# A change to a kernel

A Trainium2 kernel in Tile for eight cores. Each change is traced through the code before it is run; then its result is given, and at the end why.

## The inputs

From the reference program:

~~~python
kernel_name = 'mk_conv_preact_d2_conv_nchw384_ac6828'
~~~

The reference program's inputs, by name, type and shape, before any split over the cores:

~~~text
x: bfloat16 [4, 384, 64, 64]
L0_conv_ln_w: bfloat16 [384]
L0_conv_ln_b: bfloat16 [384]
L0_conv_in_proj_w: bfloat16 [1536, 384]
L0_conv_conv_w: bfloat16 [768, 1, 4]
L0_conv_conv_b: bfloat16 [768]
L0_conv_x_proj_w: bfloat16 [56, 768]
L0_conv_dt_w: bfloat16 [768, 24]
L0_conv_dt_b: bfloat16 [768]
L0_conv_A_log: bfloat16 [768, 16]
L0_conv_D: bfloat16 [768]
L0_conv_out_proj_w: bfloat16 [384, 768]
L1_conv_qkv_w: bfloat16 [1152, 384]
L1_conv_proj_w: bfloat16 [384, 384]
L1_conv_proj_b: bfloat16 [384]
~~~

## The kernel

This version passes the check below.

~~~python
from concourse import mybir
import concourse.bass as bass
from concourse.masks import make_identity
from concourse.libnrt import PhysicalAddress, get_dma_mask_from_physical, logical_to_physical_core_id
from concourse.mybir import AluOpType as Op, ActivationFunctionType as AF
BF, F16, F32 = mybir.dt.bfloat16, mybir.dt.float16, mybir.dt.float32
T = 512
NCH = 8
HALF = T // 2
GROUPS = [list(range(8))]
def input_shard_spec():
    return {
        "x": (("core_a", "core_b"), None, None, None),
        "L0_conv_dt_w": ("hbm", None),
        "L0_conv_dt_b": ("hbm",),
        "L0_conv_A_log": ("hbm", None),
        "L0_conv_D": ("hbm",),
    }
def kernel(tc, ins, outs):
    nc = tc.nc
    v, s, g, pe, sy = nc.vector, nc.scalar, nc.gpsimd, nc.tensor, nc.sync
    out = outs[0]
    xin = ins["x"]
    x_cl = xin[0].rearrange("c h w -> c (h w)")
    pid = sy.partition_id()
    half = pid % 2
    out_scr = nc.dram_tensor("out_scr", [4, 8, 128, 3, T], BF)
    c_scr = nc.dram_tensor("c_scr", [NCH, 16, T], F16)
    def csl(ap):
        return ap
    import contextlib
    es = contextlib.ExitStack()
    const = es.enter_context(tc.sbuf_pool(name="const", bufs=1))
    idb = const.tile([128, 128], BF, name="idb")
    idh = const.tile([128, 128], F16, name="idh")
    make_identity(nc, idb[:])
    make_identity(nc, idh[:])
    ones_h = const.tile([128, 128], F16, name="ones_h")
    g.memset(ones_h[:], 1.0)
    ones_f = const.tile([128, 128], F32, name="ones_f")
    g.memset(ones_f[:], 1.0)
    mh = const.tile([128, 1], F32, name="mh")
    g.memset(mh[:], -0.5)
    ind = const.tile([128, 3, 32], F32, name="ind")
    indT = const.tile([32, 3, 128], F32, name="indT")
    g.memset(ind[:], 1.0 / 12.0)
    g.memset(indT[:], 1.0)
    for i in range(3):
        g.affine_select(out=ind[:, i], in_=ind[:, i], compare_op=Op.is_ge, fill=0.0, base=128 * i, pattern=[[-12, 32]], channel_multiplier=1)
        g.affine_select(out=ind[:, i], in_=ind[:, i], compare_op=Op.is_ge, fill=0.0, base=11 - 128 * i, pattern=[[12, 32]], channel_multiplier=-1)
        g.affine_select(out=indT[:, i], in_=indT[:, i], compare_op=Op.is_ge, fill=0.0, base=128 * i, pattern=[[1, 128]], channel_multiplier=-12)
        g.affine_select(out=indT[:, i], in_=indT[:, i], compare_op=Op.is_ge, fill=0.0, base=11 - 128 * i, pattern=[[-1, 128]], channel_multiplier=12)
    x2 = const.tile([128, 3, NCH, HALF], F32, name="x2")
    yr_d = [nc.dram_tensor(f"yr{c}", [2, 128, 3, HALF], BF) for c in range(NCH)]
    st1 = const.tile([128, 3, NCH, 2], F32, name="st1")
    str_ = const.tile([128, 2, 6], F32, name="str_")
    opT = const.tile([128, 6, 384], BF, name="opT")
    qkT = const.tile([128, 3, 8, 2, 64], BF, name="qkT")
    vT = const.tile([128, 3, 384], BF, name="vT")
    pjT = const.tile([128, 3, 384], BF, name="pjT")
    pjb = const.tile([128, 3], F32, name="pjb")
    mamba = es.enter_context(contextlib.ExitStack())
    mc = mamba.enter_context(tc.sbuf_pool(name="mc", bufs=1))
    win = mc.tile([128, 3, 1152], F16, name="win")
    wbias = mc.tile([128, 9], F32, name="wbias")
    xpT = mc.tile([128, 6, 64], BF, name="xpT")
    dtT = mc.tile([24, 384], BF, name="dtT")
    cdg = mc.tile([128, 24, 128], BF, name="cdg")
    ddg = mc.tile([128, 3, 128], BF, name="ddg")
    cb = mc.tile([128, 6], F32, name="cb")
    dtb = mc.tile([128, 3], F32, name="dtb")
    Aneg = mc.tile([128, 3, 16], F32, name="Aneg")
    srep = mc.tile([128, 3, 128], F16, name="srep")
    gnp = mc.tile([128, 3, 3], F32, name="gnp")
    b0 = mc.tile([128, 1], F32, name="b0")
    halo = mc.tile([128, 6, 3], F16, name="halo")
    v.memset(halo[:], 0.0)
    carry = [mc.tile([128, 16], F32, name=f"carry{i}") for i in range(3)]
    with tc.sbuf_pool(name="ld", bufs=1) as ld, tc.psum_pool(name="ps0", bufs=2) as ps0:
        xk = ld.tile([128, 3, 4096], BF, name="xk")
        for q in range(4):
            for i in range(3):
                (sy if i != 1 else g).dma_start(out=xk[:, i, q * 1024:(q + 1) * 1024], in_=x_cl[i * 128:(i + 1) * 128, q * 1024:(q + 1) * 1024])
        wn = ld.tile([128, 9, 384], BF, name="wn")
        inw = ins["L0_conv_in_proj_w"]
        def rows3(dst, src):
            sy.dma_start(out=dst, in_=src.rearrange("(i p) c -> p i c", p=128))
        rows3(wn[:, 0:3], inw[bass.ds(half * 384, 384), :])
        rows3(wn[:, 3:6], inw[bass.ds(384 - half * 384, 384), :])
        rows3(wn[:, 6:9], inw[bass.ds(768 + half * 384, 384), :])
        xpn = ld.tile([56, 768], BF, name="xpn")
        xpw = ins["L0_conv_x_proj_w"]
        sy.dma_start(out=xpn[:, 0:384], in_=xpw[:, bass.ds(half * 384, 384)])
        sy.dma_start(out=xpn[:, 384:768], in_=xpw[:, bass.ds(384 - half * 384, 384)])
        dtn = ld.tile([128, 3, 24], BF, name="dtn")
        rows3(dtn[:], ins["L0_conv_dt_w"][:, :])
        smalls = ld.tile([128, 64], BF, name="smalls")
        cwn = ld.tile([128, 6, 4], BF, name="cwn")
        cw = ins["L0_conv_conv_w"].rearrange("d o k -> d (o k)")
        rows3(cwn[:, 0:3], cw[bass.ds(half * 384, 384), :])
        rows3(cwn[:, 3:6], cw[bass.ds(384 - half * 384, 384), :])
        def col(dst, src):
            sy.dma_start(out=dst, in_=src.rearrange("(i p) -> p i", p=128))
        cbv = ins["L0_conv_conv_b"]
        col(smalls[:, 0:3], cbv[bass.ds(half * 384, 384)])
        col(smalls[:, 3:6], cbv[bass.ds(384 - half * 384, 384)])
        col(smalls[:, 6:9], ins["L0_conv_dt_b"][:])
        col(smalls[:, 9:12], ins["L0_conv_D"][:])
        col(smalls[:, 12:15], ins["L0_conv_ln_w"][:])
        col(smalls[:, 15:18], ins["L0_conv_ln_b"][:])
        col(smalls[:, 18:21], ins["L1_conv_proj_b"][:])
        aln = ld.tile([128, 3, 16], BF, name="aln")
        rows3(aln[:], ins["L0_conv_A_log"][:, :])
        opn = ld.tile([128, 3, 768], BF, name="opn")
        rows3(opn[:], ins["L0_conv_out_proj_w"][:, :])
        qkn = ld.tile([128, 9, 384], BF, name="qkn")
        rows3(qkn[:], ins["L1_conv_qkv_w"][:, :])
        pjn = ld.tile([128, 3, 384], BF, name="pjn")
        rows3(pjn[:], ins["L1_conv_proj_w"][:, :])
        sm = ld.tile([128, 21], F32, name="sm")
        v.tensor_copy(sm[:], smalls[:, 0:21])
        v.tensor_copy(cb[:], smalls[:, 0:6])
        v.tensor_copy(dtb[:], smalls[:, 6:9])
        v.tensor_copy(pjb[:], smalls[:, 18:21])
        s.activation(Aneg[:], aln[:], AF.Exp)
        v.tensor_scalar(Aneg[:], Aneg[:], -1.0, None, Op.mult)
        wT = ld.tile([128, 3, 1152], BF, name="wT")
        for k in range(3):
            for j in range(3):
                pt = ps0.tile([128, 512], BF, name="pt")
                for q in range(3):
                    pe.transpose(pt[:, q * 128:(q + 1) * 128], wn[:, 3 * j + q, k * 128:(k + 1) * 128], idb[:])
                s.copy(wT[:, k, j * 384:(j + 1) * 384], pt[:, 0:384])
        lnrep = ld.tile([128, 3, 128], BF, name="lnrep")
        for k in range(3):
            v.tensor_scalar(lnrep[:, k], ones_h[:], sm[:, 12 + k:13 + k], None, Op.mult)
        meanb = ld.tile([128, 1152], F32, name="meanb")
        for j in range(3):
            pm = ps0.tile([128, 512], F32, name="pm")
            for k in range(3):
                pe.matmul(pm[:, 0:384], lnrep[:, k], wT[:, k, j * 384:(j + 1) * 384], start=(k == 0), stop=(k == 2))
            s.mul(meanb[:, j * 384:(j + 1) * 384], pm[:, 0:384], 1.0 / 384.0)
        wc = ld.tile([128, 3, 1152], F32, name="wc")
        for k in range(3):
            v.scalar_tensor_tensor(wc[:, k], wT[:, k], sm[:, 12 + k:13 + k], meanb[:], Op.mult, Op.subtract)
        pb = ps0.tile([128, 512], F32, name="pm")
        for j in range(9):
            for k in range(3):
                pe.matmul(pb[:, j:j + 1], wT[:, k, j * 128:(j + 1) * 128], smalls[:, 15 + k:16 + k], start=(k == 0), stop=(k == 2))
        v.tensor_copy(wbias[:], pb[:, 0:9])
        mv = ld.tile([128, 3, 2], F32, name="mv")
        for i in range(3):
            if i < 2:
                bs = ld.tile([128, 8, 6], F32, name=f"bs{i}")
                for q in range(8):
                    v.bn_stats(bs[:, q], xk[:, i, q * 512:(q + 1) * 512])
                v.bn_aggr(mv[:, i], bs[:].rearrange("p a b -> p (a b)"))
                msq = ld.tile([128, 1], F32, name=f"msq{i}")
                v.tensor_tensor(msq[:], mv[:, i, 0:1], mv[:, i, 0:1], Op.mult)
                v.tensor_tensor(mv[:, i, 1:2], mv[:, i, 1:2], msq[:], Op.add)
            else:
                junk = ld.tile([128, 1024], BF, name="junk")
                acc = ld.tile([128, 4, 2], F32, name="acc")
                for q in range(4):
                    s.activation(junk[:], xk[:, i, q * 1024:(q + 1) * 1024], AF.Copy, accum_out=acc[:, q, 0:1])
                    s.activation(junk[:], xk[:, i, q * 1024:(q + 1) * 1024], AF.Square, accum_out=acc[:, q, 1:2])
                v.tensor_reduce(out=mv[:, i], in_=acc[:].rearrange("p a b -> p b a"), axis=mybir.AxisListType.X, op=Op.add)
                v.tensor_scalar(mv[:, i], mv[:, i], 1.0 / 4096.0, None, Op.mult)
        def group_params(stat_list, dst, tagp):
            pg = ps0.tile([128, 512], F32, name="pm")
            for n, (i, ap) in enumerate(stat_list):
                pe.matmul(pg[0:32, 0:2], ind[:, i], ap, start=(n == 0), stop=(n == len(stat_list) - 1))
            gs = ld.tile([32, 4], F32, name=f"gs{tagp}")
            v.tensor_copy(gs[:, 0:2], pg[0:32, 0:2])
            v.tensor_tensor(gs[:, 2:3], gs[:, 0:1], gs[:, 0:1], Op.mult)
            v.tensor_tensor(gs[:, 1:2], gs[:, 1:2], gs[:, 2:3], Op.subtract)
            v.tensor_scalar(gs[:, 1:2], gs[:, 1:2], 1e-5, None, Op.add)
            g.tensor_tensor(gs[:, 1:2], gs[:, 1:2], mh[0:32, 0:1], Op.pow)
            v.scalar_tensor_tensor(gs[:, 2:3], gs[:, 0:1], -1.0, gs[:, 1:2], Op.mult, Op.mult)
            pg2 = ps0.tile([128, 512], F32, name="pm")
            for i in range(3):
                pe.matmul(pg2[:, 4 * i:4 * i + 3], indT[:, i], gs[:, 0:3], start=True, stop=True)
            v.tensor_copy(dst[:], pg2[:, 0:12].rearrange("p (i f) -> p i f", f=4)[:, :, 0:3])
        group_params([(i, mv[:, i]) for i in range(3)], gnp, "a")
        for k in range(3):
            v.tensor_scalar(win[:, k], wc[:, k], gnp[:, k, 1:2], None, Op.mult)
            v.tensor_scalar(srep[:, k], ones_h[:], gnp[:, k, 1:2], None, Op.mult)
        pb0 = ps0.tile([128, 512], F32, name="pm")
        for k in range(3):
            pe.matmul(pb0[:, 0:1], ones_f[:], gnp[:, k, 2:3], start=(k == 0), stop=(k == 2))
        v.tensor_scalar(b0[:], pb0[:, 0:1], 1.0 / 384.0, None, Op.mult)
        pt = ps0.tile([128, 512], BF, name="pt")
        for k in range(6):
            pe.transpose(pt[:, k * 64:k * 64 + 56], xpn[:, k * 128:(k + 1) * 128], idb[0:56, 0:56])
        v.memset(xpT[:], 0.0)
        ptv = pt[:, 0:384].rearrange("p (k e) -> p k e", e=64)
        v.tensor_copy(xpT[:, :, 0:24], ptv[:, :, 0:24])
        v.tensor_copy(xpT[:, :, 48:64], ptv[:, :, 24:40])
        v.tensor_copy(xpT[:, :, 32:48], ptv[:, :, 40:56])
        pt = ps0.tile([128, 512], BF, name="pt")
        for i in range(3):
            pe.transpose(pt[0:24, i * 128:(i + 1) * 128], dtn[:, i], idb[:])
        v.tensor_copy(dtT[:], pt[0:24, 0:384])
        g.tensor_tensor(cdg[:], idb[:].unsqueeze(1).to_broadcast([128, 24, 128]), cwn[:].rearrange("p j k -> p (j k)").unsqueeze(2).to_broadcast([128, 24, 128]), Op.mult)
        g.tensor_tensor(ddg[:], idb[:].unsqueeze(1).to_broadcast([128, 3, 128]), smalls[:, 9:12].unsqueeze(2).to_broadcast([128, 3, 128]), Op.mult)
        def later_weights():
            for k in range(6):
                pt = ps0.tile([128, 512], BF, name="pt")
                for o in range(3):
                    pe.transpose(pt[:, o * 128:(o + 1) * 128], opn[:, o, k * 128:(k + 1) * 128], idb[:])
                s.copy(opT[:, k], pt[:, 0:384])
            g.memset(qkT[:], 0.0)
            for k in range(3):
                for sec in range(3):
                    pt = ps0.tile([128, 512], BF, name="pt")
                    for o in range(3):
                        pe.transpose(pt[:, o * 128:(o + 1) * 128], qkn[:, 3 * sec + o, k * 128:(k + 1) * 128], idb[:])
                    if sec < 2:
                        s.copy(qkT[:, k, 4 * sec:4 * sec + 4, :, 0:48], pt[:, 0:384].rearrange("p (a b d) -> p a b d", a=4, b=2))
                    else:
                        s.copy(vT[:, k], pt[:, 0:384])
                pt = ps0.tile([128, 512], BF, name="pt")
                for o in range(3):
                    pe.transpose(pt[:, o * 128:(o + 1) * 128], pjn[:, o, k * 128:(k + 1) * 128], idb[:])
                s.copy(pjT[:, k], pt[:, 0:384])
        later_weights()
    wk = mamba.enter_context(tc.sbuf_pool(name="wk", bufs=2))
    psb = mamba.enter_context(tc.psum_pool(name="psb", bufs=3))
    psy = mamba.enter_context(tc.psum_pool(name="psy", bufs=2))
    psp = mamba.enter_context(tc.psum_pool(name="psp", bufs=3))
    for i in range(3):
        g.memset(carry[i][:], 0.0)
    cc = es.enter_context(tc.collective(
        replica_groups=GROUPS, shared_outs=[t[:] for t in yr_d] + [str_[:], out_scr[:]], sems=NCH + 1 + 4))
    SEM_ST = NCH
    SEM_OUT = NCH + 1
    def arms():
        for arm in tc.SwitchCoreId([mybir.EngineType.Pool], n=128):
            rank = arm.logical % 8
            base = arm.logical - rank
            def dst(r):
                phys = logical_to_physical_core_id(base + r, 0)
                pa = PhysicalAddress.from_phys(phys)
                return dict(pid=pa.pnc, routing_id=pa.rid, dma_engine_mask=get_dma_mask_from_physical(int(arm), phys))
            yield rank, dst
    state = {}
    def prologue(c):
        xc_in = wk.tile([128, 3, T], BF, name="xin")
        sy.dma_start(out=xc_in[:], in_=x_cl[:, c * T:(c + 1) * T].rearrange("(i p) t -> p i t", p=128))
        sq = wk.tile([128, 3, T], F16, name="scr", bufs=2)
        for k in range(3):
            s.activation(sq[:, k], xc_in[:, k], AF.Square, scale=gnp[:, k, 1:2], bias=gnp[:, k, 2:3])
        p1 = psp.tile([128, 4, 2], F32, name="pp")
        for tb in range(4):
            for k in range(3):
                pe.matmul(p1[:, tb, 0:1], xc_in[:, k, tb * 128:(tb + 1) * 128], srep[:, k, 0:1], start=(k == 0), stop=(k == 2))
            for k in range(3):
                pe.matmul(p1[:, tb, 1:2], sq[:, k, tb * 128:(tb + 1) * 128], ones_h[:, 0:1], start=(k == 0), stop=(k == 2))
        ls = wk.tile([128, 3, 4], F32, name="ls")
        v.tensor_scalar(ls[:, 0], p1[:, :, 0], 1.0 / 384.0, b0[:], Op.mult, Op.add)
        v.tensor_tensor(ls[:, 0], ls[:, 0], ls[:, 0], Op.mult)
        v.scalar_tensor_tensor(ls[:, 1], p1[:, :, 1], 1.0 / 384.0, ls[:, 0], Op.mult, Op.subtract)
        v.tensor_scalar(ls[:, 1], ls[:, 1], 1e-5, None, Op.add)
        g.tensor_tensor(ls[:, 2], ls[:, 1], mh[:].to_broadcast([128, 4]), Op.pow)
        rp = wk.tile([128, 2, 4, 2], F16, name="rp")
        rb = ls[:, 2].unsqueeze(2).to_broadcast([128, 4, 2])
        v.tensor_copy(rp[:, 0], rb)
        v.tensor_tensor(rp[:, 1], rb, rp[:, 0], Op.subtract)
        rdg = wk.tile([128, 8, 128], F16, name="rdg", bufs=1)
        v.tensor_tensor(
            rdg[:].rearrange("p n (a b) -> p n a b", b=2),
            idh[:].rearrange("p (a b) -> p a b", b=2).unsqueeze(1).to_broadcast([128, 8, 64, 2]),
            rp[:].rearrange("p e n b -> p (e n) b").unsqueeze(2).to_broadcast([128, 8, 64, 2]), Op.mult)
        rr = psp.tile([128, T], F32, name="pp")
        for tb in range(4):
            for e in range(2):
                pe.matmul(rr[:, tb * 128:(tb + 1) * 128], ones_h[:], rdg[:, 4 * e + tb], start=(e == 0), stop=(e == 1))
        xr = wk.tile([128, 3, T], F16, name="scr", bufs=2)
        for k in range(3):
            v.scalar_tensor_tensor(xr[:, k], xc_in[:, k], gnp[:, k, 0:1], rr[:], Op.subtract, Op.mult)
        xb = wk.tile([128, 6, T + 4], F16, name="xb", bufs=1)
        v.tensor_copy(xb[:, :, 0:3], halo[:])
        xco = wk.tile([128, 3, T], F16, name="xco")
        xcx = wk.tile([128, 3, T], F16, name="xcx", bufs=1)
        xc = [xco[:, k] for k in range(3)] + [xcx[:, k] for k in range(3)]
        sz = wk.tile([128, 3, T], F16, name="sz")
        for j in range(6):
            pp = psp.tile([128, T], F32, name="pp")
            for k in range(3):
                pe.matmul(pp[:], win[:, k, j * 128:(j + 1) * 128], xr[:, k], start=(k == 0), stop=(k == 2))
            s.activation(xb[:, j, 3:T + 3], pp[:], AF.Identity, bias=wbias[:, j:j + 1])
        v.tensor_copy(halo[:], xb[:, :, T:T + 3])
        for j in range(6):
            pp = psp.tile([128, T], F32, name="pp")
            for k in range(4):
                pe.matmul(pp[:], cdg[:, j * 4 + k], xb[:, j, k:k + T], start=(k == 0), stop=(k == 3))
            s.activation(xc[j], pp[:], AF.Silu, bias=cb[:, j:j + 1])
        for j in range(3):
            pp = psp.tile([128, T], F32, name="pp")
            for k in range(3):
                pe.matmul(pp[:], win[:, k, (6 + j) * 128:(7 + j) * 128], xr[:, k], start=(k == 0), stop=(k == 2))
            s.activation(sz[:, j], pp[:], AF.Silu, bias=wbias[:, 6 + j:7 + j])
        pp = psp.tile([128, T], F32, name="pp")
        for k in range(6):
            pe.matmul(pp[0:48], xpT[:, k, 0:48], xc[k], start=(k == 0), stop=(k == 5))
        dtr = wk.tile([24, T], F16, name="dtr")
        v.tensor_copy(dtr[:], pp[0:24])
        crow = wk.tile([48, T], F16, name="crow")
        s.copy(crow[32:48], pp[32:48])
        sy.dma_start(out=c_scr[c], in_=crow[32:48])
        Cb = []
        for ng in range(4):
            t_ = wk.tile([128, 4, T], F16, name=f"Cb{ng}", bufs=1)
            sy.dma_start(out=t_[:], in_=c_scr[c, 4 * ng:4 * ng + 4].unsqueeze(0).to_broadcast([128, 4, T]))
            Cb.append(t_)
        pp = psp.tile([128, T], F32, name="pp")
        for tb in range(4):
            for k in range(6):
                pe.matmul(pp[:, tb * 16:tb * 16 + 16], xc[k][:, tb * 128:(tb + 1) * 128], xpT[:, k, 48:64], start=(k == 0), stop=(k == 5))
        bt = wk.tile([128, 4, 16, 2], F16, name="bt")
        for tb in range(4):
            v.tensor_copy(bt[:, :, tb * 4:tb * 4 + 4], pp[:, tb * 16:tb * 16 + 16].rearrange("p (a n) -> p a n", a=4).unsqueeze(3).to_broadcast([128, 4, 4, 2]))
        dt = wk.tile([128, 3, T], F32, name="dt")
        for j in range(3):
            pp = psp.tile([128, T], F32, name="pp")
            pe.matmul(pp[:], dtT[:, j * 128:(j + 1) * 128], dtr[:], start=True, stop=True)
            s.activation(dt[:, j], pp[:], AF.Softplus, bias=dtb[:, j:j + 1])
        u = wk.tile([128, 3, T], BF, name="scr", bufs=2)
        g.tensor_tensor(u[:], dt[:], xco[:], Op.mult)
        uT = wk.tile([128, 4, 384], BF, name="uT")
        for h in range(2):
            pt = psp.tile([128, 2, 384], BF, name="pp")
            for q in range(2):
                for j in range(3):
                    tb = 2 * h + q
                    pe.transpose(pt[:, q, j * 128:(j + 1) * 128], u[:, j, tb * 128:(tb + 1) * 128], idb[:])
            s.copy(uT[:, 2 * h:2 * h + 2], pt[:])
        dg = []
        for ng in range(4):
            t_ = wk.tile([128, 16, 128], F16, name=f"dg{ng}", bufs=1)
            v.tensor_tensor(
                t_[:].rearrange("p n (a b) -> p n a b", b=2),
                idh[:].rearrange("p (a b) -> p a b", b=2).unsqueeze(1).to_broadcast([128, 16, 64, 2]),
                bt[:, ng].unsqueeze(2).to_broadcast([128, 16, 64, 2]), Op.mult)
            dg.append(t_)
        return dict(xc=xco, sz=sz, Cb=Cb, dt=dt, uT=uT, dg=dg)
    def scan(c, P, mid):
        yh = wk.tile([128, 2, 3, HALF], BF, name="yh")
        for i in range(3):
            if i == 1:
                mid()
            py = psy.tile([128, T], F32, name="py")
            pe.matmul(py[:], ddg[:, i], P["xc"][:, i], start=True, stop=False)
            for ng in range(4):
                h = wk.tile([128, 4, T], BF, name="h", bufs=3)
                for q in range(4):
                    n = ng * 4 + q
                    pb = psb.tile([128, T], F32, name="pb")
                    for tb in range(4):
                        pe.matmul(pb[:, tb * 128:(tb + 1) * 128], P["uT"][:, tb, i * 128:(i + 1) * 128], P["dg"][ng][:, tb * 4 + q], start=True, stop=True)
                    a = wk.tile([128, T], F32, name="a", bufs=6)
                    s.activation(a[:], P["dt"][:, i], AF.Exp, scale=Aneg[:, i, n:n + 1])
                    v.tensor_tensor_scan(h[:, q], a[:], pb[:], carry[i][:, n:n + 1], Op.mult, Op.add)
                g.tensor_copy(carry[i][:, ng * 4:ng * 4 + 4], h[:, :, T - 1])
                hc = wk.tile([128, 4, T], BF, name="hc", bufs=2)
                g.tensor_tensor(hc[:], h[:], P["Cb"][ng][:], Op.mult)
                for q in range(4):
                    pe.matmul(py[:], idb[:], hc[:, q], start=False, stop=(ng == 3 and q == 3))
            v.tensor_tensor(yh[:, :, i], py[:].rearrange("p (h t) -> p h t", h=2), P["sz"][:, i].rearrange("p (h t) -> p h t", h=2), Op.mult)
        for rank, dst in arms():
            b, gg = rank // 2, rank % 2
            for o in range(2):
                cc.remote_dma(yr_d[c][gg], yh[:, o], remote_sem=cc.sems[c], **dst(2 * b + o))
        cc.wait_inc(cc.sems[c], 32, acquire=[yr_d[c][:]])
    def outproj(c):
        yr = wk.tile([128, 2, 3, HALF], BF, name="yr", bufs=1)
        sy.dma_start(out=yr[:], in_=yr_d[c][:].rearrange("g p i t -> p g i t"))
        xo = wk.tile([128, 3, HALF], BF, name="xo", bufs=1)
        sy.dma_start(out=xo[:], in_=x_cl[:, c * T:(c + 1) * T][:, bass.ds(half * HALF, HALF)].rearrange("(i p) t -> p i t", p=128))
        for o in range(3):
            pp = psp.tile([128, T], F32, name="pp")
            for k in range(6):
                pe.matmul(pp[:, 0:HALF], opT[:, k, o * 128:(o + 1) * 128], yr[:, k // 3, k % 3], start=(k == 0), stop=(k == 5))
            v.scalar_tensor_tensor(x2[:, o, c], pp[:, 0:HALF], 1.0, xo[:, o], Op.mult, Op.add, accum_out=st1[:, o, c, 0:1])
            jk = wk.tile([128, HALF], BF, name="jk")
            s.activation(jk[:], x2[:, o, c], AF.Square, accum_out=st1[:, o, c, 1:2])
    P = prologue(0)
    for c in range(NCH):
        nxt = {}
        def mid():
            if c + 1 < NCH:
                nxt["p"] = prologue(c + 1)
            if c >= 1:
                outproj(c - 1)
        scan(c, P, mid)
        P = nxt.get("p")
    outproj(NCH - 1)
    mamba.close()
    tp = es.enter_context(tc.sbuf_pool(name="tp", bufs=2))
    t1 = es.enter_context(tc.sbuf_pool(name="t1", bufs=1))
    pq = es.enter_context(tc.psum_pool(name="pq", bufs=2))
    st2 = t1.tile([128, 6], F32, name="st2")
    v.tensor_reduce(out=st2[:].rearrange("p (i f) -> p i f", f=2), in_=st1[:].rearrange("p i c f -> p i f c"), axis=mybir.AxisListType.X, op=Op.add)
    for rank, dst in arms():
        b, gg = rank // 2, rank % 2
        for o in range(2):
            cc.remote_dma(str_[:, gg], st2[:], remote_sem=cc.sems[SEM_ST], **dst(2 * b + o))
    cc.wait_inc(cc.sems[SEM_ST], 32, acquire=[str_[:]])
    pg = pq.tile([128, 512], F32, name="pa")
    for n in range(6):
        i, gg = n // 2, n % 2
        pe.matmul(pg[0:32, 0:2], ind[:, i], str_[:, gg, 2 * i:2 * i + 2], start=(n == 0), stop=(n == 5))
    gs = t1.tile([32, 4], F32, name="gs")
    v.tensor_scalar(gs[:, 0:2], pg[0:32, 0:2], 1.0 / 4096.0, None, Op.mult)
    v.tensor_tensor(gs[:, 2:3], gs[:, 0:1], gs[:, 0:1], Op.mult)
    v.tensor_tensor(gs[:, 1:2], gs[:, 1:2], gs[:, 2:3], Op.subtract)
    v.tensor_scalar(gs[:, 1:2], gs[:, 1:2], 1e-5, None, Op.add)
    g.tensor_tensor(gs[:, 1:2], gs[:, 1:2], mh[0:32, 0:1], Op.pow)
    v.scalar_tensor_tensor(gs[:, 2:3], gs[:, 0:1], -1.0, gs[:, 1:2], Op.mult, Op.mult)
    pg2 = pq.tile([128, 512], F32, name="pa")
    for i in range(3):
        pe.matmul(pg2[:, 4 * i:4 * i + 3], indT[:, i], gs[:, 0:3], start=True, stop=True)
    gn2 = t1.tile([128, 3, 3], F32, name="gn2")
    v.tensor_copy(gn2[:], pg2[:, 0:12].rearrange("p (i f) -> p i f", f=4)[:, :, 0:3])
    x2n = t1.tile([128, 3, 4, T], F16, name="x2n")
    scale = 48 ** -0.5
    for pc in range(4):
        for k in range(3):
            v.tensor_scalar(x2n[:, k, pc].rearrange("p (a t) -> p a t", a=2), x2[:, k, 2 * pc:2 * pc + 2], gn2[:, k, 0:1], gn2[:, k, 1:2], Op.subtract, Op.mult)
        qk = tp.tile([128, 8, T], F16, name="qk")
        for m in range(8):
            pp = pq.tile([128, 512], F32, name="pa")
            for k in range(3):
                pe.matmul(pp[:], qkT[:, k, m].rearrange("p a b -> p (a b)"), x2n[:, k, pc], start=(k == 0), stop=(k == 2))
            (s.copy if m % 2 == 0 else v.tensor_copy)(qk[:, m], pp[:])
        on = tp.tile([128, 3, T], F16, name="on")
        for tt in range(4):
            tsl = slice(tt * 128, (tt + 1) * 128)
            pv = pq.tile([128, 512], F32, name="pa")
            for k in range(3):
                pe.matmul(pv[:, 0:384], x2n[:, k, pc, tsl], vT[:, k], start=(k == 0), stop=(k == 2))
            va = tp.tile([128, 8, 48], F16, name="va")
            s.copy(va[:].rearrange("p a b -> p (a b)"), pv[:, 0:384])
            mx = tp.tile([128, 2, 4], F32, name="mx")
            sc = tp.tile([128, 2, 4, 64], F32, name="sc")
            for par in range(2):
                ps = pq.tile([128, 4, 64], F32, name=f"psc{par}")
                r0 = par * 64
                for a in range(4):
                    for e in range(2):
                        cs = slice(tt * 128 + e * 64, tt * 128 + e * 64 + 64)
                        pe.matmul(ps[e * 64:(e + 1) * 64, a], qk[r0:r0 + 48, a, cs], qk[r0:r0 + 48, 4 + a, cs], start=True, stop=True)
                v.tensor_reduce(out=mx[:, par], in_=ps[:], axis=mybir.AxisListType.X, op=Op.max)
                v.tensor_tensor(sc[:, par], ps[:], mx[:, par].unsqueeze(2).to_broadcast([128, 4, 64]), Op.subtract)
            pr = tp.tile([128, 2, 4, 64], F16, name="pr")
            s.activation(pr[:], sc[:], AF.Exp, scale=scale)
            sums = tp.tile([128, 2, 4], F32, name="sums")
            v.tensor_reduce(out=sums[:], in_=pr[:], axis=mybir.AxisListType.X, op=Op.add)
            v.reciprocal(sums[:], sums[:])
            ptp = pq.tile([128, 2, 2, 128], F16, name="pa")
            for par in range(2):
                for ah in range(2):
                    pe.transpose(ptp[:, par, ah], pr[:, par, 2 * ah:2 * ah + 2].rearrange("p a b -> p (a b)"), idh[:])
            pT = tp.tile([128, 2, 2, 2, 64], F16, name="pT")
            for e in range(2):
                for hh in range(2):
                    (v.tensor_copy if hh == 0 else s.copy)(pT[e * 64:(e + 1) * 64, :, :, hh], ptp[hh * 64:(hh + 1) * 64, :, :, e * 64:(e + 1) * 64])
            ob = tp.tile([128, 8, 48], F16, name="ob")
            for e in range(2):
                po = pq.tile([128, 8, 48], F32, name=f"psc{e}")
                rs = slice(e * 64, (e + 1) * 64)
                for par in range(2):
                    for a in range(4):
                        pe.matmul(po[rs, 2 * a + par], pT[rs, par, a // 2, a % 2], va[rs, 2 * a + par], start=True, stop=True)
                v.tensor_tensor(ob[rs].rearrange("p (a b) d -> p a b d", b=2), po[rs].rearrange("p (a b) d -> p a b d", b=2), sums[rs].rearrange("p b a -> p a b").unsqueeze(3).to_broadcast([64, 4, 2, 48]), Op.mult)
            pot = pq.tile([128, 3, 128], F16, name="pa")
            obf = ob[:].rearrange("p a b -> p (a b)")
            for k in range(3):
                pe.transpose(pot[:, k], obf[:, k * 128:(k + 1) * 128], idh[:])
            s.copy(on[:, :, tsl], pot[:])
        ot = tp.tile([128, 3, T], BF, name="ot")
        for o in range(3):
            pp = pq.tile([128, 512], F32, name="pa")
            for k in range(3):
                pe.matmul(pp[:], pjT[:, k, o * 128:(o + 1) * 128], on[:, k], start=(k == 0), stop=(k == 2))
            v.scalar_tensor_tensor(ot[:, o], pp[:], pjb[:, o:o + 1], x2[:, o, 2 * pc:2 * pc + 2].rearrange("p a t -> p (a t)"), Op.add, Op.add)
        inc = cc.remote_dma_broadcast_einops(out_scr[pc], ot[:], remote_sem=cc.sems[SEM_OUT + pc], repeat="R p i t -> S R p i t")
        cc.wait_inc(cc.sems[SEM_OUT + pc], inc, acquire=[out_scr[pc]])
        for b in range(4):
            ov = out[b].rearrange("(i p) h w -> p i (h w)", p=128).rearrange("p i (c h t) -> p i c h t", c=NCH, h=2)
            for gg in range(2):
                for i in range(3):
                    (sy if gg == 0 else nc.scalar).dma_start(
                        out=ov[:, i, 2 * pc:2 * pc + 2, gg],
                        in_=out_scr[pc, 2 * b + gg, :, i].rearrange("p (c t) -> p c t", c=2))
    es.close()
~~~

## The check

Each version is built for the chip and then run in the instruction-level simulator with its race detector on. The run must end, and the outputs must be finite and agree with the reference within bounds. A version can fail by a data race, a semaphore race, a deadlock, NaN or inf, wrong values, a read of memory that it has not written, or a refusal by the build. The simulator fills memory that was never written with NaN and refuses most reads of bytes that still belong to an earlier tile. Tile gives a tile its slot at its first write; tiles of one tag take their slots in the order in which the code first writes them, while other ready work may be reordered; a deadlock over slots is found when the kernel is built. The race detector takes semaphore waits and drains, with what follows from them, as order. Queue order serves between TensorE's matmuls and transposes, except in the row-tile case below; on another engine it does not order a compute instruction's write after an earlier compute instruction's read, whatever the distance. It also counts as data races, when nothing orders them, two engines on one PSUM bank and 32-partition quadrant, reads included; two matmuls from different row tiles of one tiling mode into one bank and quadrant; and two Pool instructions in which different Q7 cores both read or both write the same 16 partitions, the cores being counted from each operand's start partition. A wait on an engine's compute instruction covers its earlier compute instructions. Most reads of SBUF or PSUM bytes last written under another tensor's name are refused, padding included.

## Change 1, to the kernel above

~~~diff
--- before.py
+++ after.py
@@ -243,25 +243,36 @@
                 pa = PhysicalAddress.from_phys(phys)
                 return dict(pid=pa.pnc, routing_id=pa.rid, dma_engine_mask=get_dma_mask_from_physical(int(arm), phys))
             yield rank, dst
-    state = {}
-    def prologue(c):
-        xc_in = wk.tile([128, 3, T], BF, name="xin")
-        sy.dma_start(out=xc_in[:], in_=x_cl[:, c * T:(c + 1) * T].rearrange("(i p) t -> p i t", p=128))
+    ENG = mybir.EngineType
+    NA = 4
+    NB = 2
+    def prologue(c, R):
+        xin = wk.tile([128, 3, T], BF, name="xin")
+        sy.dma_start(out=xin[:], in_=x_cl[:, c * T:(c + 1) * T].rearrange("(i p) t -> p i t", p=128))
+        yield
+        yield
         sq = wk.tile([128, 3, T], F16, name="scr", bufs=2)
         for k in range(3):
-            s.activation(sq[:, k], xc_in[:, k], AF.Square, scale=gnp[:, k, 1:2], bias=gnp[:, k, 2:3])
+            s.activation(sq[:, k], xin[:, k], AF.Square, scale=gnp[:, k, 1:2], bias=gnp[:, k, 2:3])
+            yield
+        yield
         p1 = psp.tile([128, 4, 2], F32, name="pp")
         for tb in range(4):
             for k in range(3):
-                pe.matmul(p1[:, tb, 0:1], xc_in[:, k, tb * 128:(tb + 1) * 128], srep[:, k, 0:1], start=(k == 0), stop=(k == 2))
+                pe.matmul(p1[:, tb, 0:1], xin[:, k, tb * 128:(tb + 1) * 128], srep[:, k, 0:1], start=(k == 0), stop=(k == 2))
             for k in range(3):
                 pe.matmul(p1[:, tb, 1:2], sq[:, k, tb * 128:(tb + 1) * 128], ones_h[:, 0:1], start=(k == 0), stop=(k == 2))
+            if tb % 2:
+                yield
+        yield
         ls = wk.tile([128, 3, 4], F32, name="ls")
         v.tensor_scalar(ls[:, 0], p1[:, :, 0], 1.0 / 384.0, b0[:], Op.mult, Op.add)
         v.tensor_tensor(ls[:, 0], ls[:, 0], ls[:, 0], Op.mult)
         v.scalar_tensor_tensor(ls[:, 1], p1[:, :, 1], 1.0 / 384.0, ls[:, 0], Op.mult, Op.subtract)
         v.tensor_scalar(ls[:, 1], ls[:, 1], 1e-5, None, Op.add)
         g.tensor_tensor(ls[:, 2], ls[:, 1], mh[:].to_broadcast([128, 4]), Op.pow)
+        for _ in range(5):
+            yield
         rp = wk.tile([128, 2, 4, 2], F16, name="rp")
         rb = ls[:, 2].unsqueeze(2).to_broadcast([128, 4, 2])
         v.tensor_copy(rp[:, 0], rb)
@@ -271,41 +282,49 @@
             rdg[:].rearrange("p n (a b) -> p n a b", b=2),
             idh[:].rearrange("p (a b) -> p a b", b=2).unsqueeze(1).to_broadcast([128, 8, 64, 2]),
             rp[:].rearrange("p e n b -> p (e n) b").unsqueeze(2).to_broadcast([128, 8, 64, 2]), Op.mult)
+        yield
         rr = psp.tile([128, T], F32, name="pp")
         for tb in range(4):
             for e in range(2):
                 pe.matmul(rr[:, tb * 128:(tb + 1) * 128], ones_h[:], rdg[:, 4 * e + tb], start=(e == 0), stop=(e == 1))
+        yield
         xr = wk.tile([128, 3, T], F16, name="scr", bufs=2)
         for k in range(3):
-            v.scalar_tensor_tensor(xr[:, k], xc_in[:, k], gnp[:, k, 0:1], rr[:], Op.subtract, Op.mult)
+            v.scalar_tensor_tensor(xr[:, k], xin[:, k], gnp[:, k, 0:1], rr[:], Op.subtract, Op.mult)
+            yield
         xb = wk.tile([128, 6, T + 4], F16, name="xb", bufs=1)
-        v.tensor_copy(xb[:, :, 0:3], halo[:])
+        g.tensor_copy(xb[:, :, 0:3], halo[:])
+        for j in range(6):
+            pp = psp.tile([128, T], F32, name="pp")
+            for k in range(3):
+                pe.matmul(pp[:], win[:, k, j * 128:(j + 1) * 128], xr[:, k], start=(k == 0), stop=(k == 2))
+            s.activation(xb[:, j, 3:T + 3], pp[:], AF.Identity, bias=wbias[:, j:j + 1])
+            yield
+        g.tensor_copy(halo[:], xb[:, :, T:T + 3])
         xco = wk.tile([128, 3, T], F16, name="xco")
         xcx = wk.tile([128, 3, T], F16, name="xcx", bufs=1)
         xc = [xco[:, k] for k in range(3)] + [xcx[:, k] for k in range(3)]
         sz = wk.tile([128, 3, T], F16, name="sz")
-        for j in range(6):
-            pp = psp.tile([128, T], F32, name="pp")
-            for k in range(3):
-                pe.matmul(pp[:], win[:, k, j * 128:(j + 1) * 128], xr[:, k], start=(k == 0), stop=(k == 2))
-            s.activation(xb[:, j, 3:T + 3], pp[:], AF.Identity, bias=wbias[:, j:j + 1])
-        v.tensor_copy(halo[:], xb[:, :, T:T + 3])
+        R["hold"] = True
         for j in range(6):
             pp = psp.tile([128, T], F32, name="pp")
             for k in range(4):
                 pe.matmul(pp[:], cdg[:, j * 4 + k], xb[:, j, k:k + T], start=(k == 0), stop=(k == 3))
             s.activation(xc[j], pp[:], AF.Silu, bias=cb[:, j:j + 1])
+            yield
         for j in range(3):
             pp = psp.tile([128, T], F32, name="pp")
             for k in range(3):
                 pe.matmul(pp[:], win[:, k, (6 + j) * 128:(7 + j) * 128], xr[:, k], start=(k == 0), stop=(k == 2))
             s.activation(sz[:, j], pp[:], AF.Silu, bias=wbias[:, 6 + j:7 + j])
+            yield
+        R["hold"] = False
         pp = psp.tile([128, T], F32, name="pp")
         for k in range(6):
             pe.matmul(pp[0:48], xpT[:, k, 0:48], xc[k], start=(k == 0), stop=(k == 5))
-        dtr = wk.tile([24, T], F16, name="dtr")
-        v.tensor_copy(dtr[:], pp[0:24])
-        crow = wk.tile([48, T], F16, name="crow")
+        dtr = wk.tile([24, T], F16, name="dtr", bufs=1)
+        s.copy(dtr[:], pp[0:24])
+        crow = wk.tile([48, T], F16, name="crow", bufs=1)
         s.copy(crow[32:48], pp[32:48])
         sy.dma_start(out=c_scr[c], in_=crow[32:48])
         Cb = []
@@ -313,20 +332,31 @@
             t_ = wk.tile([128, 4, T], F16, name=f"Cb{ng}", bufs=1)
             sy.dma_start(out=t_[:], in_=c_scr[c, 4 * ng:4 * ng + 4].unsqueeze(0).to_broadcast([128, 4, T]))
             Cb.append(t_)
+        yield
+        dt = wk.tile([128, 3, T], F32, name="dt")
+        R["hold"] = True
+        for j in range(3):
+            pp = psp.tile([128, T], F32, name="pp")
+            pe.matmul(pp[:], dtT[:, j * 128:(j + 1) * 128], dtr[:], start=True, stop=True)
+            s.activation(dt[:, j], pp[:], AF.Softplus, bias=dtb[:, j:j + 1])
+        R["hold"] = False
+        R["dt"] = dt
+        yield
         pp = psp.tile([128, T], F32, name="pp")
         for tb in range(4):
             for k in range(6):
                 pe.matmul(pp[:, tb * 16:tb * 16 + 16], xc[k][:, tb * 128:(tb + 1) * 128], xpT[:, k, 48:64], start=(k == 0), stop=(k == 5))
+            if tb % 2:
+                yield
         bt = wk.tile([128, 4, 16, 2], F16, name="bt")
         for tb in range(4):
             v.tensor_copy(bt[:, :, tb * 4:tb * 4 + 4], pp[:, tb * 16:tb * 16 + 16].rearrange("p (a n) -> p a n", a=4).unsqueeze(3).to_broadcast([128, 4, 4, 2]))
-        dt = wk.tile([128, 3, T], F32, name="dt")
+        R.update(xc=xco, sz=sz, Cb=Cb, bt=bt, dg=[None] * 4)
+        u = wk.tile([128, 3, T], BF, name="scr", bufs=2)
         for j in range(3):
-            pp = psp.tile([128, T], F32, name="pp")
-            pe.matmul(pp[:], dtT[:, j * 128:(j + 1) * 128], dtr[:], start=True, stop=True)
-            s.activation(dt[:, j], pp[:], AF.Softplus, bias=dtb[:, j:j + 1])
-        u = wk.tile([128, 3, T], BF, name="scr", bufs=2)
-        g.tensor_tensor(u[:], dt[:], xco[:], Op.mult)
+            g.tensor_tensor(u[:, j], dt[:, j], xco[:, j], Op.mult)
+        for _ in range(5):
+            yield
         uT = wk.tile([128, 4, 384], BF, name="uT")
         for h in range(2):
             pt = psp.tile([128, 2, 384], BF, name="pp")
@@ -335,66 +365,136 @@
                     tb = 2 * h + q
                     pe.transpose(pt[:, q, j * 128:(j + 1) * 128], u[:, j, tb * 128:(tb + 1) * 128], idb[:])
             s.copy(uT[:, 2 * h:2 * h + 2], pt[:])
-        dg = []
-        for ng in range(4):
-            t_ = wk.tile([128, 16, 128], F16, name=f"dg{ng}", bufs=1)
-            v.tensor_tensor(
-                t_[:].rearrange("p n (a b) -> p n a b", b=2),
-                idh[:].rearrange("p (a b) -> p a b", b=2).unsqueeze(1).to_broadcast([128, 16, 64, 2]),
-                bt[:, ng].unsqueeze(2).to_broadcast([128, 16, 64, 2]), Op.mult)
-            dg.append(t_)
-        return dict(xc=xco, sz=sz, Cb=Cb, dt=dt, uT=uT, dg=dg)
-    def scan(c, P, mid):
-        yh = wk.tile([128, 2, 3, HALF], BF, name="yh")
-        for i in range(3):
-            if i == 1:
-                mid()
-            py = psy.tile([128, T], F32, name="py")
-            pe.matmul(py[:], ddg[:, i], P["xc"][:, i], start=True, stop=False)
-            for ng in range(4):
-                h = wk.tile([128, 4, T], BF, name="h", bufs=3)
-                for q in range(4):
-                    n = ng * 4 + q
-                    pb = psb.tile([128, T], F32, name="pb")
-                    for tb in range(4):
-                        pe.matmul(pb[:, tb * 128:(tb + 1) * 128], P["uT"][:, tb, i * 128:(i + 1) * 128], P["dg"][ng][:, tb * 4 + q], start=True, stop=True)
-                    a = wk.tile([128, T], F32, name="a", bufs=6)
-                    s.activation(a[:], P["dt"][:, i], AF.Exp, scale=Aneg[:, i, n:n + 1])
-                    v.tensor_tensor_scan(h[:, q], a[:], pb[:], carry[i][:, n:n + 1], Op.mult, Op.add)
-                g.tensor_copy(carry[i][:, ng * 4:ng * 4 + 4], h[:, :, T - 1])
-                hc = wk.tile([128, 4, T], BF, name="hc", bufs=2)
-                g.tensor_tensor(hc[:], h[:], P["Cb"][ng][:], Op.mult)
-                for q in range(4):
-                    pe.matmul(py[:], idb[:], hc[:, q], start=False, stop=(ng == 3 and q == 3))
-            v.tensor_tensor(yh[:, :, i], py[:].rearrange("p (h t) -> p h t", h=2), P["sz"][:, i].rearrange("p (h t) -> p h t", h=2), Op.mult)
+            yield
+        R["uT"] = uT
+    def build_dg(R, ng):
+        t_ = wk.tile([128, 16, 128], F16, name=f"dg{ng}", bufs=1)
+        v.tensor_tensor(
+            t_[:].rearrange("p n (a b) -> p n a b", b=2),
+            idh[:].rearrange("p (a b) -> p a b", b=2).unsqueeze(1).to_broadcast([128, 16, 64, 2]),
+            R["bt"][:, ng].unsqueeze(2).to_broadcast([128, 16, 64, 2]), Op.mult)
+        R["dg"][ng] = t_
+    def outproj(c):
+        yr = wk.tile([128, 2, 3, HALF], BF, name="yr", bufs=1)
+        sy.dma_start(out=yr[:], in_=yr_d[c][:].rearrange("g p i t -> p g i t"))
+        xo = wk.tile([128, 3, HALF], BF, name="xo", bufs=1)
+        sy.dma_start(out=xo[:], in_=x_cl[:, c * T:(c + 1) * T][:, bass.ds(half * HALF, HALF)].rearrange("(i p) t -> p i t", p=128))
+        for _ in range(4):
+            yield
+        for o in range(3):
+            pp = psp.tile([128, T], F32, name="pp")
+            for k in range(6):
+                pe.matmul(pp[:, 0:HALF], opT[:, k, o * 128:(o + 1) * 128], yr[:, k // 3, k % 3], start=(k == 0), stop=(k == 5))
+            yield
+            v.scalar_tensor_tensor(x2[:, o, c], pp[:, 0:HALF], 1.0, xo[:, o], Op.mult, Op.add, accum_out=st1[:, o, c, 0:1])
+            yield
+            jk = wk.tile([128, HALF], BF, name="jk")
+            s.activation(jk[:], x2[:, o, c], AF.Square, accum_out=st1[:, o, c, 1:2])
+            yield
+    def send_y(c, yh):
         for rank, dst in arms():
             b, gg = rank // 2, rank % 2
             for o in range(2):
                 cc.remote_dma(yr_d[c][gg], yh[:, o], remote_sem=cc.sems[c], **dst(2 * b + o))
         cc.wait_inc(cc.sems[c], 32, acquire=[yr_d[c][:]])
-    def outproj(c):
-        yr = wk.tile([128, 2, 3, HALF], BF, name="yr", bufs=1)
-        sy.dma_start(out=yr[:], in_=yr_d[c][:].rearrange("g p i t -> p g i t"))
-        xo = wk.tile([128, 3, HALF], BF, name="xo", bufs=1)
-        sy.dma_start(out=xo[:], in_=x_cl[:, c * T:(c + 1) * T][:, bass.ds(half * HALF, HALF)].rearrange("(i p) t -> p i t", p=128))
-        for o in range(3):
-            pp = psp.tile([128, T], F32, name="pp")
-            for k in range(6):
-                pe.matmul(pp[:, 0:HALF], opT[:, k, o * 128:(o + 1) * 128], yr[:, k // 3, k % 3], start=(k == 0), stop=(k == 5))
-            v.scalar_tensor_tensor(x2[:, o, c], pp[:, 0:HALF], 1.0, xo[:, o], Op.mult, Op.add, accum_out=st1[:, o, c, 0:1])
-            jk = wk.tile([128, HALF], BF, name="jk")
-            s.activation(jk[:], x2[:, o, c], AF.Square, accum_out=st1[:, o, c, 1:2])
-    P = prologue(0)
-    for c in range(NCH):
-        nxt = {}
-        def mid():
-            if c + 1 < NCH:
-                nxt["p"] = prologue(c + 1)
-            if c >= 1:
-                outproj(c - 1)
-        scan(c, P, mid)
-        P = nxt.get("p")
-    outproj(NCH - 1)
+    steps = [(c, i, n) for c in range(NCH) for i in range(3) for n in range(16)]
+    NS = len(steps)
+    Rs = [dict(hold=False) for _ in range(NCH)]
+    abuf, bbuf, hbuf, hcb, pyb, yhb = {}, {}, {}, {}, {}, {}
+    def emit_a(t):
+        c, i, n = steps[t]
+        a = wk.tile([128, T], F32, name="a", bufs=11)
+        s.activation(a[:], Rs[c]["dt"][:, i], AF.Exp, scale=Aneg[:, i, n:n + 1])
+        abuf[t] = a
+    def emit_b(t):
+        c, i, n = steps[t]
+        R = Rs[c]
+        pb = psb.tile([128, T], F32, name="pb")
+        for tb in range(4):
+            pe.matmul(pb[:, tb * 128:(tb + 1) * 128], R["uT"][:, tb, i * 128:(i + 1) * 128], R["dg"][n // 4][:, tb * 4 + n % 4], start=True, stop=True)
+        bbuf[t] = pb
+    def emit_scan(t):
+        c, i, n = steps[t]
+        if n % 4 == 0:
+            hbuf[t // 4] = wk.tile([128, 4, T], BF, name="h", bufs=3)
+        h = hbuf[t // 4]
+        v.tensor_tensor_scan(h[:, n % 4], abuf.pop(t)[:], bbuf.pop(t)[:], carry[i][:, n:n + 1], Op.mult, Op.add)
+        if n % 4 == 3:
+            ng = n // 4
+            hc = wk.tile([128, 4, T], BF, name="hc", bufs=3)
+            g.tensor_copy(carry[i][:, ng * 4:ng * 4 + 4], h[:, :, T - 1])
+            g.tensor_tensor(hc[:], h[:], Rs[c]["Cb"][ng][:], Op.mult)
+            hcb[t // 4] = hc
+    def emit_y(grp):
+        c, i, n = steps[4 * grp]
+        if n == 0:
+            pyb[c, i] = psy.tile([128, T], F32, name="py")
+            pe.matmul(pyb[c, i][:], ddg[:, i], Rs[c]["xc"][:, i], start=True, stop=False)
+        hc = hcb.pop(grp)
+        for q in range(4):
+            pe.matmul(pyb[c, i][:], idb[:], hc[:, q], start=False, stop=(n == 12 and q == 3))
+    def emit_yh(c, i):
+        if i == 0:
+            yhb[c] = wk.tile([128, 2, 3, HALF], BF, name="yh")
+        v.tensor_tensor(yhb[c][:, :, i], pyb.pop((c, i))[:].rearrange("p (h t) -> p h t", h=2), Rs[c]["sz"][:, i].rearrange("p (h t) -> p h t", h=2), Op.mult)
+        if i == 2:
+            send_y(c, yhb.pop(c))
+    with tc.manual_schedule(engines={ENG.PE, ENG.DVE, ENG.Activation, ENG.Pool}):
+        for _ in prologue(0, Rs[0]):
+            pass
+        for ng in range(4):
+            build_dg(Rs[0], ng)
+        ta = tb_ = 0
+        bgs = []
+        pend = []
+        YLAG = 7
+        def advance(twice):
+            for bg in list(bgs):
+                for _ in range(2 if twice else 1):
+                    try:
+                        next(bg)
+                    except StopIteration:
+                        bgs.remove(bg)
+                        break
+        for t in range(NS + 16):
+            if t < NS:
+                c, i, n = steps[t]
+                k = t % 48
+                if k == 0 and c + 1 < NCH:
+                    bgs.append(prologue(c + 1, Rs[c + 1]))
+                if k == 24 and c >= 1:
+                    bgs.append(outproj(c - 1))
+                if i == 2 and n in (6, 10, 14) and c + 1 < NCH:
+                    pend.append((c + 1, (n - 6) // 4))
+                if i == 0 and n == 1 and c > 0:
+                    pend.append((c, 3))
+                while pend and "bt" in Rs[pend[0][0]]:
+                    pc_, ng_ = pend.pop(0)
+                    build_dg(Rs[pc_], ng_)
+                hold = c + 1 < NCH and Rs[c + 1]["hold"]
+                emitted = 0
+                while ta < NS and (ta <= t or (not hold and emitted < 2 and ta <= t + 9 and "dt" in Rs[steps[ta][0]])):
+                    emit_a(ta)
+                    ta += 1
+                    emitted += 1
+                while tb_ < NS and (tb_ <= t or (tb_ <= t + NB and "uT" in Rs[steps[tb_][0]] and Rs[steps[tb_][0]]["dg"][steps[tb_][2] // 4] is not None)):
+                    emit_b(tb_)
+                    tb_ += 1
+                emit_scan(t)
+                advance(k % 2 == 0 and not hold)
+            u_ = t - YLAG
+            if u_ >= 0 and u_ % 4 == 3 and u_ < NS:
+                emit_y(u_ // 4)
+            u_ = t - YLAG - 3
+            if u_ >= 0 and u_ % 16 == 15 and u_ < NS:
+                emit_yh(steps[u_][0], steps[u_][1])
+        for bg in bgs:
+            for _ in bg:
+                pass
+        for _ in outproj(NCH - 2):
+            pass
+        for _ in outproj(NCH - 1):
+            pass
     mamba.close()
     tp = es.enter_context(tc.sbuf_pool(name="tp", bufs=2))
     t1 = es.enter_context(tc.sbuf_pool(name="t1", bufs=1))
@@ -484,13 +584,17 @@
             for k in range(3):
                 pe.matmul(pp[:], pjT[:, k, o * 128:(o + 1) * 128], on[:, k], start=(k == 0), stop=(k == 2))
             v.scalar_tensor_tensor(ot[:, o], pp[:], pjb[:, o:o + 1], x2[:, o, 2 * pc:2 * pc + 2].rearrange("p a t -> p (a t)"), Op.add, Op.add)
-        inc = cc.remote_dma_broadcast_einops(out_scr[pc], ot[:], remote_sem=cc.sems[SEM_OUT + pc], repeat="R p i t -> S R p i t")
-        cc.wait_inc(cc.sems[SEM_OUT + pc], inc, acquire=[out_scr[pc]])
-        for b in range(4):
-            ov = out[b].rearrange("(i p) h w -> p i (h w)", p=128).rearrange("p i (c h t) -> p i c h t", c=NCH, h=2)
-            for gg in range(2):
-                for i in range(3):
-                    (sy if gg == 0 else nc.scalar).dma_start(
-                        out=ov[:, i, 2 * pc:2 * pc + 2, gg],
-                        in_=out_scr[pc, 2 * b + gg, :, i].rearrange("p (c t) -> p c t", c=2))
+        for rank, dst in arms():
+            cc.remote_dma(out_scr[pc, rank], ot[:], remote_sem=cc.sems[SEM_OUT + pc], **dst(0))
+            if rank == 0:
+                cc.wait_inc(cc.sems[SEM_OUT + pc], 96, acquire=[out_scr[pc]])
+        for arm in tc.Switch({mybir.EngineType.SP: pid}, 8):
+            if arm == 0:
+                for b in range(4):
+                    ov = out[b].rearrange("(i p) h w -> p i (h w)", p=128).rearrange("p i (c h t) -> p i c h t", c=NCH, h=2)
+                    for gg in range(2):
+                        for i in range(3):
+                            sy.dma_start(
+                                out=ov[:, i, 2 * pc:2 * pc + 2, gg],
+                                in_=out_scr[pc, 2 * b + gg, :, i].rearrange("p (c t) -> p c t", c=2))
     es.close()
~~~

### Trace

1. Hunks in order.
   - The prologue becomes a generator. It moves `halo` copies to Pool and `dtr` to ScalarE, puts `dt` before `bt`, splits `u`, and sets `dtr`/`crow` to one slot.
   - `dg` building leaves the prologue for `build_dg`; `outproj` becomes a generator; sending becomes `send_y`.
   - `scan` is replaced by `emit_a/b/scan/y/yh` over 384 steps under `tc.manual_schedule`, with `a` at 11 slots and `hc` at 3.
   - A tail runs `outproj(NCH - 2)` and `outproj(NCH - 1)`.
   - The output broadcast becomes a send to `dst(0)`, a wait of 96 on rank 0, and SP stores in arm 0 only.

2. Space in bytes, per partition.
   - `const`: 43,456, of which `x2` is 24,576, `qkT` 6,144 and `opT` 4,608.
   - `mc`: 16,800, of which `win` is 6,912 and `cdg` 6,144.
   - `wk` part one: xin 6,144, scr 6,144, ls+rp 192, rdg 2,048, xb 6,192, xco 6,144, xcx 3,072, sz 6,144, dtr+crow 2,048, Cb 16,384, bt 512.
   - `wk` part two: dt 12,288, uT 6,144, dg 16,384, yh 6,144, h 12,288, a 22,528, hc 12,288, yr 3,072, xo 1,536, jk 1,024. The `wk` total is 148,720.
   - Grand total: 208,976 against about 208 KiB (the Trainium skill's SBUF page). About 4,000 remain. PSUM is 3+2+3 = 8 banks.

3. Lookahead slots. `ta <= t + 9` leaves steps t..t+9 in `a`, ten tiles in 11 slots. `tb_ <= t + NB` leaves t, t+1, t+2 in `pb`, three in 3; the matmul for t+2 needs step t-1's slot, whose scan was issued earlier on VectorE. `hc` of group G is made at 4G+3 and read by `emit_y` at 4G+10; group G+3 asks for the slot at 4G+15. Each release is issued before its request.

4. Does every value exist when forced? Prologue trips: 2 after step 0, 3 after 1, 24 after 15, 26 after 16. Trip 26 sets `hold`, so one trip per step follows. Thirty-four yields precede the `Cb` block (2+3+1+2+1+5+1+1+3+6+6+3), so it runs on trip 35, at k=25. `dt` is trip 36 at k=26, `bt` trip 39 at k=28, and `uT` ends on trip 46 at k=32. The next chunk's first step is k=48, so `Rs[c]["dt"]` and `["uT"]` exist.

5. Are `dg` slots rebuilt too early? `dg0` is asked for at k=38 and its last reader is step 35. `dg1` is at 42 after 39, `dg2` at 46 after 43, and `dg3` at step 1 of the next chunk after 47. The readers were issued earlier on TensorE, and `dg3` is needed only at n=12. No cycle.

6. Can SP block `outproj`? `Cb3` of c+1 needs the slot whose last reader is Pool's `hc` at step 47 of c. If `yr` were queued behind it, TensorE's `outproj` matmuls would wait for a later scan. `outproj(c-1)` is appended at k=24 and its first trip issues `yr` and `xo` there; `Cb` comes at k=25. So `yr` precedes. The next `xin`, at k=0, follows step 47, whose work does not depend on it.

7. `pp` slots with two generators. `outproj` takes its first `pp` on its trip 5, at k=27, with the reader on trip 6 at k=28. Between them the prologue runs trips 39 and 40, which take no new `pp`. At k=31 and 32 one transpose tile comes after the o=2 tile and before its reader. At most two are open in three slots.

8. `scr`: sq, xr, u alternate in two slots. `u` takes sq's after the p1 matmuls, the next `sq` takes xr's after the z matmuls, and the next `xr` takes u's after the transposes. These readers precede each request.

9. Pool operands. `halo`, `xb`, `carry`, `h`, `hc`, `u`, `dt` and `xco` are all SBUF and start at partition 0. `s.copy(dtr[:], pp[0:24])` reads rows that the `pp[0:48]` matmul wrote. The old `halo` is read into `xb` before the new one is stored, and Tile orders the pair.

10. `send_y(c)` comes at step 48c+57, ten after the last scan. The read of `yr_d[c]` is at 48(c+1)+24, behind that wait. For c=7, `emit_yh` runs at t=393, inside `NS + 16` = 400.

11. Tail duplication. At c=7, k=24 appends `outproj(6)`, and the tail calls `outproj(NCH - 2)`, also 6. The second run rewrites `x2[:, o, 6]` and `st1[:, o, 6]` from the unchanged `yr_d[6]`. `st1` is never cleared even in the passing code, so `accum_out` stores rather than adds to old contents. Redundant, with identical values.

12. Is 96 enough for eight sends to rank 0? `cc.wait_inc(cc.sems[c], 32...)` covers two sends, 16 each, and 8 × 16 would be 128. That pair is the core itself and its neighbour. The new sends cross the chip, and `dst` passes `get_dma_mask_from_physical(int(arm), phys)`, a mask depending on both ends. The skill's tensor-engine page gives two dies of four cores. Four sends at 16 and four at 8 would be exactly 96, but the mask's contents are left out. If each send gives 16, two blocks could be read before landing. Open, with 96 matching a die split.

13. Stores. `out_scr[pc, rank]` has a distinct rank per sender, and the `2 * b + gg` reads match. Rank 0's `acquire=[out_scr[pc]]` precedes SP's reads. Only core 0 writes `out`; whether the check reads other cores is not printed.

14. Weighing. Slots, banks, bytes and step order close. The riskiest new access is rank 0's read of `out_scr[pc]`, guarded by `cc.wait_inc(cc.sems[SEM_OUT + pc], 96, acquire=[out_scr[pc]])`. It holds if cross-die sends carry half the increments. The forecast leans to a pass, with that count as the main doubt.

Verdict before the run: it passes the check (chance of passing: 62 in 100).

### Result

The version passed the check.

## Why change 1 passed

A near version produced NaN or inf:

~~~text
concourse.bass_interp.WorkerFailure: Worker process crashed during simulation: 2 (exit code 1), 7 (exit code 1), 8 (exit code 1)
Worker 2 raised bass_rust.NonfiniteError: out_scr has 65536 nan elements, 100%
(The other workers' errors are in this exception's `raised`, and on stderr.)
~~~

From that version to this one:

~~~diff
--- before.py
+++ after.py
@@ -589,10 +589,12 @@
             if rank == 0:
                 cc.wait_inc(cc.sems[SEM_OUT + pc], 96, acquire=[out_scr[pc]])
-        for b in range(4):
-            ov = out[b].rearrange("(i p) h w -> p i (h w)", p=128).rearrange("p i (c h t) -> p i c h t", c=NCH, h=2)
-            for gg in range(2):
-                for i in range(3):
-                    sy.dma_start(
-                        out=ov[:, i, 2 * pc:2 * pc + 2, gg],
-                        in_=out_scr[pc, 2 * b + gg, :, i].rearrange("p (c t) -> p c t", c=2))
+        for arm in tc.Switch({mybir.EngineType.SP: pid}, 8):
+            if arm == 0:
+                for b in range(4):
+                    ov = out[b].rearrange("(i p) h w -> p i (h w)", p=128).rearrange("p i (c h t) -> p i c h t", c=NCH, h=2)
+                    for gg in range(2):
+                        for i in range(3):
+                            sy.dma_start(
+                                out=ov[:, i, 2 * pc:2 * pc + 2, gg],
+                                in_=out_scr[pc, 2 * b + gg, :, i].rearrange("p (c t) -> p c t", c=2))
     es.close()
~~~

The place where this could most easily break is the read of `out_scr`. After the change every rank sends with `**dst(0)`, so only rank 0's copy of `out_scr` is ever filled. On the other seven cores it stays unwritten.

The near version let every core run the stores. A core with no wait in its arm is padded up to the largest total at the join, so nothing held its read back; it then loaded `out_scr[pc, 2 * b + gg, :, i]`, which is 128 × 512 = 65,536 elements. That is the message's "65536 nan elements, 100%": one store's whole source was unwritten. Workers 2, 7 and 8 are named; the other non-zero cores likely had the same fault.

`for arm in tc.Switch({mybir.EngineType.SP: pid}, 8):` with `if arm == 0:` keeps the read on the core that was sent the data. There the announced 96 with `acquire=[out_scr[pc]]` makes this core's reads wait for all eight blocks. The deciding rule, from the check and the message: the simulator fills memory that was never written with NaN, and a version can fail by reading it. The padding is the tools' behaviour.

On a chip. No chip run of this version is shown, and a pass in the simulator leaves that open.

The trace in hindsight. The forecast was right. Step 13 decided the place, noting that only core 0 stores, but it did not say that the other seven cores' `out_scr` is unwritten, which is what `if arm == 0:` guards against. Step 6's "So `yr` precedes" rests on issue order on SP, which is not among the `engines` of `manual_schedule`. Step 12's "Four sends at 16 and four at 8" is a guess over a mask not printed; the pass settles that 96 suits the simulator, not the split. Step 2 pads small tiles but counts `xb` as 6,192, padded 6,208; the total becomes 208,992, still under about 208 KiB. The other counts recompute, including trip 35 at k=25. Step 11's rerun did no damage.

To carry over. When an all-to-all push becomes a gather to one core, check that every later read of the receive buffer is confined to that core, since a wait declared only in its arm does not fill the buffer elsewhere.
